# A change to a kernel

A Trainium2 kernel in Tile for eight cores. Each change is traced through the code before it is run; then its result is given, and at the end why.

## The reference

~~~python
import numpy as np
import jax
import jax.numpy as jnp
def _softmax(x, axis=-1):
    return jax.nn.softmax(x, axis=axis)
def _gelu(x):
    return jax.nn.gelu(x, approximate=True)
def _silu(x):
    return jax.nn.silu(x)
def _sigmoid(x):
    return jax.nn.sigmoid(x)
def _layernorm(x, axis=-1, eps=1e-05):
    m = jnp.mean(x, axis=axis, keepdims=True)
    v = jnp.var(x, axis=axis, keepdims=True)
    return (x - m) / jnp.sqrt(v + eps)
def _scatter_add(tgt, idx, src, axis=0):
    return tgt.at[idx].add(src)
def _segment_sum(src, seg, n):
    return jax.ops.segment_sum(src, seg, n)
kernel_name = 'mk_seq_postln_d1_jaxref_r4_4009cc'
def setup_float32(seed: int=0):
    np.random.seed(seed)
    _w = jnp.asarray
    def _L0_attn_setup():
        import jax, jax.numpy as jnp
        import numpy as np
        D_MODEL = 256
        NHEAD = 16
        HEAD_DIM = D_MODEL // NHEAD
        B, L = (4, 1024)
        LN_EPS = 1e-05
        def _retention(v, lam):
            def step(state, v_t):
                state = lam[None, :, None] * state + v_t
                return (state, state)
            v_l_first = jnp.swapaxes(v, 0, 1)
            init = jnp.zeros(v_l_first.shape[1:], dtype=v.dtype)
            _, states = jax.lax.scan(step, init, v_l_first)
            return jnp.swapaxes(states, 0, 1)
        key = jax.random.key(0)
        ks = jax.random.split(key, 8)
        x = jax.random.normal(ks[0], (B, L, D_MODEL), dtype=jnp.float32)
        sin = jnp.zeros((L, HEAD_DIM), dtype=jnp.float32)
        cos = jnp.zeros((L, HEAD_DIM), dtype=jnp.float32)
        decay = jax.random.uniform(ks[1], (NHEAD, 2, 1), dtype=jnp.float32)
        scale = 0.02
        Wq = jax.random.normal(ks[2], (D_MODEL, D_MODEL), dtype=jnp.float32) * scale
        Wv = jax.random.normal(ks[3], (D_MODEL, D_MODEL), dtype=jnp.float32) * scale
        Wo = jax.random.normal(ks[4], (D_MODEL, D_MODEL), dtype=jnp.float32) * scale
        Wg = jax.random.normal(ks[5], (D_MODEL, D_MODEL), dtype=jnp.float32) * scale
        ln_g = jnp.ones((D_MODEL,), dtype=jnp.float32)
        ln_b = jnp.zeros((D_MODEL,), dtype=jnp.float32)
        return {'x': x, 'sin': sin, 'cos': cos, 'decay': decay, 'Wq': Wq, 'Wv': Wv, 'Wo': Wo, 'Wg': Wg, 'ln_g': ln_g, 'ln_b': ln_b}
    _L0_attn_in = _L0_attn_setup()
    def _L0_ffn_setup():
        import jax, jax.numpy as jnp
        import numpy as np
        TOP_K = 2
        N_EXPERTS = 8
        key = jax.random.key(0)
        k_x, k_g, k_w1, k_w2 = jax.random.split(key, 4)
        B, S, d_in, d_hid, d_out, E = (8, 512, 256, 512, 256, N_EXPERTS)
        s_gate = float(np.sqrt(6.0 / (d_in + E)))
        s_w1 = float(np.sqrt(6.0 / (d_in + d_hid)))
        s_w2 = float(np.sqrt(6.0 / (d_hid + d_out)))
        x = jax.random.normal(k_x, (B, S, d_in), dtype=jnp.float32)
        gate_W = jax.random.uniform(k_g, (d_in, E), jnp.float32, -s_gate, s_gate)
        W1 = jax.random.uniform(k_w1, (E, d_in, d_hid), jnp.float32, -s_w1, s_w1)
        b1 = jnp.zeros((E, d_hid), jnp.float32)
        W2 = jax.random.uniform(k_w2, (E, d_hid, d_out), jnp.float32, -s_w2, s_w2)
        b2 = jnp.zeros((E, d_out), jnp.float32)
        return {'x': x, 'gate_W': gate_W, 'W1': W1, 'b1': b1, 'W2': W2, 'b2': b2}
    _L0_ffn_in = _L0_ffn_setup()
    _d = {'L0_attn_x': _L0_attn_in['x'], 'L0_attn_sin': _L0_attn_in['sin'], 'L0_attn_cos': _L0_attn_in['cos'], 'L0_attn_decay': _L0_attn_in['decay'], 'L0_attn_Wq': _L0_attn_in['Wq'], 'L0_attn_Wv': _L0_attn_in['Wv'], 'L0_attn_Wo': _L0_attn_in['Wo'], 'L0_attn_Wg': _L0_attn_in['Wg'], 'L0_attn_ln_g': _L0_attn_in['ln_g'], 'L0_attn_ln_b': _L0_attn_in['ln_b'], 'L0_ffn_gate_W': _L0_ffn_in['gate_W'], 'L0_ffn_W1': _L0_ffn_in['W1'], 'L0_ffn_b1': _L0_ffn_in['b1'], 'L0_ffn_W2': _L0_ffn_in['W2'], 'L0_ffn_b2': _L0_ffn_in['b2']}
    _x0 = _d['L0_attn_x']
    _d['L0_attn_x'] = jax.random.normal(jax.random.fold_in(jax.random.key(0), 1), (2, 4096, 256), dtype=_x0.dtype)
    del _x0
    return _d
def reference_float32(L0_attn_x, L0_attn_sin, L0_attn_cos, L0_attn_decay, L0_attn_Wq, L0_attn_Wv, L0_attn_Wo, L0_attn_Wg, L0_attn_ln_g, L0_attn_ln_b, L0_ffn_gate_W, L0_ffn_W1, L0_ffn_b1, L0_ffn_W2, L0_ffn_b2):
    def _L0_attn_ref(x, sin, cos, decay, Wq, Wv, Wo, Wg, ln_g, ln_b):
        import jax, jax.numpy as jnp
        import numpy as np
        D_MODEL = 256
        NHEAD = 16
        HEAD_DIM = D_MODEL // NHEAD
        B, L = (4, 1024)
        LN_EPS = 1e-05
        def _retention(v, lam):
            def step(state, v_t):
                state = lam[None, :, None] * state + v_t
                return (state, state)
            v_l_first = jnp.swapaxes(v, 0, 1)
            init = jnp.zeros(v_l_first.shape[1:], dtype=v.dtype)
            _, states = jax.lax.scan(step, init, v_l_first)
            return jnp.swapaxes(states, 0, 1)
        del sin, cos
        Bx, Lx, D = x.shape
        H = decay.shape[0]
        Dh = D // H
        q = (x @ Wq.T).reshape(Bx, Lx, H, Dh)
        v = (x @ Wv.T).reshape(Bx, Lx, H, Dh)
        lam = decay[:, 1, 0]
        state = _retention(v, lam)
        y = (q * state).reshape(Bx, Lx, D)
        mu = jnp.mean(y, axis=-1, keepdims=True)
        var = jnp.mean(jnp.square(y - mu), axis=-1, keepdims=True)
        y = (y - mu) * jax.lax.rsqrt(var + LN_EPS) * ln_g + ln_b
        gate = jax.nn.silu(x @ Wg.T)
        y = y * gate
        return y @ Wo.T
    def _L0_ffn_ref(x, gate_W, W1, b1, W2, b2):
        import jax, jax.numpy as jnp
        import numpy as np
        TOP_K = 2
        N_EXPERTS = 8
        E = W1.shape[0]
        d_in = x.shape[-1]
        d_out = W2.shape[-1]
        x_flat = x.reshape(-1, d_in)
        logits = x_flat @ gate_W
        gates = jax.nn.softmax(logits, axis=-1)
        tk_g, tk_i = jax.lax.top_k(gates, TOP_K)
        tk_g = tk_g / (jnp.sum(tk_g, axis=-1, keepdims=True) + 1e-08)
        cw = jnp.sum(jax.nn.one_hot(tk_i, E, dtype=x.dtype) * tk_g[..., None], axis=1)
        out = x_flat
        for e in range(E):
            h = jax.nn.relu(x_flat @ W1[e] + b1[e])
            out = out + cw[:, e:e + 1] * (h @ W2[e] + b2[e])
        return out.reshape(x.shape[:-1] + (d_out,))
    x = L0_attn_x
    x = _layernorm(x + _L0_attn_ref(x, L0_attn_sin, L0_attn_cos, L0_attn_decay, L0_attn_Wq, L0_attn_Wv, L0_attn_Wo, L0_attn_Wg, L0_attn_ln_g, L0_attn_ln_b), axis=-1)
    x = _layernorm(x + _L0_ffn_ref(x, L0_ffn_gate_W, L0_ffn_W1, L0_ffn_b1, L0_ffn_W2, L0_ffn_b2), axis=-1)
    return x
_drawn_inputs = setup_float32
def setup_float32(seed=0):
    import zlib
    import numpy as np
    out = dict(_drawn_inputs(seed))
    spreads = {'L0_attn_sin': (0.0, 0.1),
     'L0_attn_cos': (0.0, 0.1),
     'L0_attn_ln_g': (1.0, 0.6),
     'L0_attn_ln_b': (0.0, 0.57),
     'L0_ffn_b1': (0.0, 0.268),
     'L0_ffn_b2': (0.0, 0.1)}
    factors = {}
    for name, (base, spread) in spreads.items():
        noise = np.random.default_rng([zlib.crc32(name.encode()), seed]).standard_normal(out[name].shape)
        drawn = base * np.exp(spread * noise) if base else spread * noise
        out[name] = jnp.asarray(drawn.astype(out[name].dtype))
    for name, factor in factors.items():
        out[name] = (out[name] * factor).astype(out[name].dtype)
    return out
def setup_inputs():
    return {k: jnp.asarray(v).astype(jnp.bfloat16) for k, v in setup_float32(0).items()}
def reference(**inputs):
    out = reference_float32(**{k: v.astype(jnp.float32) for k, v in inputs.items()})
    return jax.tree.map(lambda v: v.astype(jnp.bfloat16), out)
~~~

## The kernel

This version passes the check below.

~~~python
import numpy as np
import ml_dtypes
import concourse.bass as bass
import concourse.libnrt as libnrt
import concourse.replica_groups as rgroups
from concourse import mybir
F = mybir.dt.float32
B = mybir.dt.bfloat16
I32 = mybir.dt.int32
U32 = mybir.dt.uint32
ACT = mybir.ActivationFunctionType
ALU = mybir.AluOpType
AX = mybir.AxisListType
C = 56
CP = 64
CH = [2, 2, 2, 2]
EPS = 1e-5
_A = [("id", 128), ("hm", 32), ("bit", 7), ("one", 1), ("e8", 8)]
_B = [("dg", 128), ("off", 128), ("tri", 128), ("io", 64), ("id2", 128)]
def _offsets(spec):
    o, n = {}, 0
    for k, w in spec:
        o[k] = slice(n, n + w)
        n += w
    return o, n
def _tables():
    p = np.arange(128)
    v = {
        "id": np.eye(128),
        "hm": np.stack([(j * 8 + p // 16)[:, None] == np.arange(16)[None] for j in range(2)], 1).reshape(128, 32),
        "bit": np.stack([((127 - p) >> b) & 1 for b in range(7)], 1),
        "one": np.full((128, 1), 1.0 / 256),
        "e8": np.tile(np.arange(8), (128, 1)),
        "dg": np.eye(128) - 1.0 / 256,
        "off": np.full((128, 128), -1.0 / 256),
        "tri": p[:, None] < p[None, :],
        "io": np.tile(np.where(np.arange(64) < C, np.arange(64) + 1, 300), (128, 1)),
        "id2": 2 * np.eye(128),
    }
    return [np.concatenate([np.asarray(v[k], np.float32) for k, _ in s], 1).astype(ml_dtypes.bfloat16) for s in (_A, _B)]
def _carry_masks():
    m = np.zeros((8, 128, 3, 8), np.float32)
    for r in range(8):
        for k in range(3):
            s = r % 4 - 1 - k
            if s >= 0:
                m[r, :, k, (r // 4) * 4 + s] = 1.0
    return m.reshape(8, 128 * 24)
def _phys(arm, r):
    return libnrt.logical_to_physical_core_id(arm.logical - arm.logical % 8 + r, arm.node_id_4)
def _mask(arm, s, r):
    return rgroups.get_dma_mask_from_physical(_phys(arm, s), _phys(arm, r))
def input_shard_spec():
    return {"L0_attn_x": ("core_a", ("core_b", "hbm"), None)}
def kernel(tc, ins, outs):
    nc = tc.nc
    V, S, G, T = nc.vector, nc.scalar, nc.gpsimd, nc.tensor
    x = ins["L0_attn_x"]
    out = outs[0]
    pid = nc.gpsimd.partition_id()
    spid = nc.sync.partition_id()
    ta, tb = _tables()
    ca_d = nc.inline_tensor(ta)
    cb_d = nc.inline_tensor(tb)
    msk_d = nc.inline_tensor(_carry_masks())
    (oa, na), (ob_, nb_) = _offsets(_A), _offsets(_B)
    N8 = len(CH)
    with tc.sbuf_pool(name="sb", bufs=1) as sb, tc.sbuf_pool(name="wk", bufs=3) as wk, \
            tc.psum_pool(name="ps", bufs=2) as ps:
        eall = sb.tile([128, 8, 2], F, name="eall")
        every = sb.tile([128, 8, 8 * 256], B, name="every")
        xt = sb.tile([128, 8, 256], B, name="xt")
        csa = sb.tile([128, na], B, name="csa")
        csb = sb.tile([128, nb_], B, name="csb")
        K = {k: csa[:, s] for k, s in oa.items()}
        K.update({k: csb[:, s] for k, s in ob_.items()})
        dec = sb.tile([128, 32], B, name="dec")
        wr = {n: sb.tile([128, 2, 256], B, name="r" + n) for n in ("Wv", "Wq", "Wg", "Wo")}
        rows = sb.tile([36, 128], B, name="rows")
        gw = sb.tile([128, 2, 8], B, name="gw")
        b2r = sb.tile([64, 256], B, name="b2r")
        G.memset(b2r[:], 0.0)
        cmask = sb.tile([128, 3, 8], F, name="cmask")
        W1 = sb.tile([128, 8, 2, 512], B, name="W1")
        W2 = sb.tile([128, 8, 4, 256], B, name="W2")
        def wload(eng, n):
            eng.dma_start(wr[n][:], ins["L0_attn_" + n][:].rearrange("(k p) d -> p k d", p=128))
        nc.sync.dma_start(dec[:], ins["L0_attn_decay"][:].rearrange("h a b -> (h a b)").unsqueeze(0).to_broadcast([128, 32]))
        nc.scalar.dma_start(csa[:], ca_d[:])
        nc.sync.dma_start(xt[:, 0:4], x[0, 0:512, :].rearrange("(b p) d -> p b d", p=128))
        nc.scalar.dma_start(xt[:, 4:8], x[0, 512:1024, :].rearrange("(b p) d -> p b d", p=128))
        wload(nc.sync, "Wv")
        warm = sb.tile([128, 1], F, name="warm")
        G.memset(warm[:], 0.0)
        S.activation(warm[:], warm[:], ACT.Tanh)
        wload(nc.scalar, "Wq")
        wload(nc.sync, "Wg")
        nc.scalar.dma_start(csb[:], cb_d[:])
        wload(nc.sync, "Wo")
        nc.sync.dma_start(rows[0:32], ins["L0_ffn_b1"][:].rearrange("e (c p) -> (e c) p", p=128))
        nc.sync.dma_start(rows[32:34], ins["L0_attn_ln_g"][:].rearrange("(c p) -> c p", p=128))
        nc.sync.dma_start(rows[34:36], ins["L0_attn_ln_b"][:].rearrange("(c p) -> c p", p=128))
        nc.sync.dma_start(gw[:], ins["L0_ffn_gate_W"][:].rearrange("(k p) e -> p k e", p=128))
        for b in range(2):
            nc.sync.dma_start(b2r[b * 32:b * 32 + 8], ins["L0_ffn_b2"][:])
        G.dma_start(cmask[:].rearrange("p a b -> p (a b)"), msk_d[bass.ds(pid, 1), :].rearrange("o (p c) -> (o p) c", p=128))
        ident = K["id"]
        mh = sb.tile([128, 1], F, name="mh")
        G.memset(mh[:], -0.5)
        def rsq(o, v, shp):
            V.tensor_scalar(o, v, EPS, None, ALU.add)
            G.tensor_tensor(o, o, mh[:].to_broadcast(shp), ALU.pow)
        lam0 = dec[:].rearrange("p (h a) -> p h a", a=2)[:, :, 1]
        sq = sb.tile([128, 10, 16], F, name="sq")
        fb = sb.tile([128, 7, 16], F, name="fb")
        R = sb.tile([128, 4, 16], F, name="R")
        Q = sb.tile([128, 8, 16], F, name="Q")
        Pb = sb.tile([128, 8, 16], B, name="Pb")
        bits = K["bit"].unsqueeze(2).to_broadcast([128, 7, 16])
        with tc.manual_schedule(engines={mybir.EngineType.DVE}):
            V.tensor_tensor(sq[:, 1], lam0, lam0, ALU.mult)
            V.tensor_copy(sq[:, 0], lam0)
            V.memset(Q[:, 7], 1.0)
            for b in range(1, 4):
                V.tensor_tensor(sq[:, b + 1], sq[:, b], sq[:, b], ALU.mult)
            V.scalar_tensor_tensor(fb[:, 0:4], sq[:, 0:4], 1.0, bits[:, 0:4], ALU.subtract, ALU.mult)
            V.tensor_tensor(sq[:, 5], sq[:, 4], sq[:, 4], ALU.mult)
            V.tensor_scalar(fb[:, 0:4], fb[:, 0:4], 1.0, None, ALU.add)
            V.tensor_tensor(sq[:, 6], sq[:, 5], sq[:, 5], ALU.mult)
            V.tensor_tensor(R[:, 0:2], fb[:, 0:2], fb[:, 2:4], ALU.mult)
            V.tensor_tensor(sq[:, 7], sq[:, 6], sq[:, 6], ALU.mult)
            V.scalar_tensor_tensor(fb[:, 4:7], sq[:, 4:7], 1.0, bits[:, 4:7], ALU.subtract, ALU.mult)
            V.tensor_tensor(sq[:, 8], sq[:, 7], sq[:, 7], ALU.mult)
            V.tensor_copy(Q[:, 6], sq[:, 7])
            V.tensor_scalar(fb[:, 4:7], fb[:, 4:7], 1.0, None, ALU.add)
            V.tensor_tensor(sq[:, 9], sq[:, 8], sq[:, 8], ALU.mult)
            V.tensor_tensor(Q[:, 4:6], Q[:, 6:8], sq[:, 8].unsqueeze(1).to_broadcast([128, 2, 16]), ALU.mult)
            V.tensor_tensor(R[:, 0:2], R[:, 0:2], fb[:, 4:6], ALU.mult)
            V.tensor_tensor(R[:, 2], R[:, 0], fb[:, 6], ALU.mult)
            V.tensor_tensor(Q[:, 0:4], Q[:, 4:8], sq[:, 9].unsqueeze(1).to_broadcast([128, 4, 16]), ALU.mult)
            V.tensor_tensor(R[:, 3], R[:, 1], R[:, 2], ALU.mult)
            V.tensor_tensor(Pb[:], Q[:], R[:, 3].unsqueeze(1).to_broadcast([128, 8, 16]), ALU.mult)
        lamc = sb.tile([128, 2], F, name="lamc")
        tmp16 = sb.tile([128, 2, 16], F, name="tmp16")
        hm = K["hm"].rearrange("p (j h) -> p j h", j=2)
        def cp(eng, dst, src):
            if eng is S:
                S.copy(dst, src)
            else:
                eng.tensor_copy(dst, src)
        def transposes(dst, srcs, eng, tag):
            p = ps.tile([128, 4, 128], B, name=tag, bufs=3 if tag == "fa" else 2)
            for i, s_ in enumerate(srcs):
                T.transpose(p[:, i], s_, ident)
            cp(eng, dst, p[:, 0:len(srcs)])
        xT = sb.tile([128, 2, 1024], B, name="xT")
        wT = {}
        def wtrans(n, eng):
            wT[n] = sb.tile([128, 2, 256], B, name="t" + n)
            transposes(wT[n][:].rearrange("p k (c q) -> p k c q", q=128).rearrange("p k c q -> p (k c) q"),
                       [wr[n][:, c, k * 128:k * 128 + 128] for k in range(2) for c in range(2)], eng, "ph")
        def xtrans(b0, eng, tag):
            transposes(xT[:, :, b0 * 128:b0 * 128 + 256].rearrange("p k (b q) -> p k b q", q=128),
                       [xt[:, b0 + b, k * 128:k * 128 + 128] for k in range(2) for b in range(2)], eng, tag)
        def transposes2(b0, eng, tag):
            p = ps.tile([128, 2, 2, 128], B, name=tag, bufs=3 if tag == "fa" else 2)
            for k in range(2):
                for b in range(2):
                    T.transpose(p[:, k, b], xt[:, b0 + b, k * 128:k * 128 + 128], ident)
            cp(eng, xT[:, :, b0 * 128:b0 * 128 + 256], p[:].rearrange("p k b q -> p k (b q)"))
        wtrans("Wv", S)
        zp = ps.tile([128, 2, 16], F, name="fa", bufs=3)
        for k in range(2):
            for j in range(8):
                T.matmul(zp[:, k], xt[:, j, k * 128:k * 128 + 128], Pb[:, j], start=j == 0, stop=j == 7)
        zb = sb.tile([128, 2, 16], B, name="zb")
        V.tensor_copy(zb[:], zp[:])
        ep = ps.tile([128, 2, 16], F, name="fa", bufs=3)
        for j in range(2):
            for k in range(2):
                T.matmul(ep[:, j], wT["Wv"][:, k, j * 128:j * 128 + 128], zb[:, k], start=k == 0, stop=k == 1)
        V.tensor_tensor(tmp16[:], ep[:], hm, ALU.mult)
        eloc = sb.tile([128, 2], F, name="eloc")
        V.tensor_reduce(eloc[:], tmp16[:], AX.X, ALU.add)
        with tc.collective(replica_groups=[list(range(8))], shared_outs=[eall[:], every[:]], sems=1 + N8) as cc:
            inc = cc.remote_dma_broadcast_einops(eall[:], eloc[:], remote_sem=cc.sems[0], repeat="R p f -> S p R f")
            cc.wait_inc(cc.sems[0], inc, acquire=[eall[:]])
            transposes2(0, V, "py")
            wtrans("Wq", S)
            wtrans("Wg", S)
            V.tensor_tensor(tmp16[:], hm, sq[:, 0].unsqueeze(1).to_broadcast([128, 2, 16]), ALU.mult)
            V.tensor_reduce(lamc[:], tmp16[:], AX.X, ALU.add)
            lk = sb.tile([128, 2], F, name="lk")
            V.tensor_tensor(tmp16[:], hm, sq[:, 9].unsqueeze(1).to_broadcast([128, 2, 16]), ALU.mult)
            V.tensor_reduce(lk[:], tmp16[:], AX.X, ALU.add)
            V.tensor_tensor(lk[:], lk[:], lk[:], ALU.mult)
            coef = sb.tile([128, 2, 8], F, name="coef")
            for j in range(2):
                V.scalar_tensor_tensor(coef[:, j], cmask[:, 2], lk[:, j:j + 1], cmask[:, 1], ALU.mult, ALU.add)
                V.scalar_tensor_tensor(coef[:, j], coef[:, j], lk[:, j:j + 1], cmask[:, 0], ALU.mult, ALU.add)
            ct = sb.tile([128, 2, 8], F, name="ct")
            V.tensor_tensor(ct[:], eall[:].rearrange("p r j -> p j r"), coef[:], ALU.mult)
            carry = sb.tile([128, 2], F, name="carry")
            V.tensor_reduce(carry[:], ct[:], AX.X, ALU.add)
            V.tensor_copy(W1[:, 0, 0, 0:2], eall[:, 0])
            with tc.manual_schedule(engines={mybir.EngineType.SP}):
                for e in range(0, 8, 2):
                    for k in range(2):
                        nc.sync.dma_start(W1[:, e:e + 2, k], ins["L0_ffn_W1"][e:e + 2, k * 128:k * 128 + 128, :].rearrange("e p h -> p e h"))
                    nc.sync.dma_start(W2[:, e:e + 2], ins["L0_ffn_W2"][e:e + 2].rearrange("e (c p) d -> p e c d", p=128))
            cols = sb.tile([128, 36], F, name="cols")
            pc = ps.tile([128, 4, 128], B, name="py")
            T.transpose(pc[:, 0, 0:36], rows[:], ident[0:36, 0:36])
            V.tensor_copy(cols[:], pc[:, 0, 0:36])
            gb = sb.tile([128, 4], F, name="gb")
            V.tensor_scalar(gb[:], cols[:, 32:36], 0.5, None, ALU.mult)
            nb1 = sb.tile([128, 32], F, name="nb1")
            G.tensor_scalar(nb1[:], cols[:, 0:32], -1.0, None, ALU.mult)
            WoG = sb.tile([128, 2, 264], B, name="WoG")
            WoB = sb.tile([128, 2, 264], B, name="WoB")
            po = ps.tile([128, 4, 128], B, name="ph")
            for k in range(2):
                for c in range(2):
                    T.transpose(po[:, k * 2 + c], wr["Wo"][:, c, k * 128:k * 128 + 128], ident)
            pg = ps.tile([128, 2, 8], F, name="py")
            for k in range(2):
                for c in range(2):
                    T.matmul(pg[:, k], wr["Wo"][:, c, k * 128:k * 128 + 128], gw[:, c], start=c == 0, stop=c == 1)
            for k in range(2):
                for (w, o) in ((WoG, 0), (WoB, 2)):
                    sc = gb[:, o + k:o + k + 1]
                    src = po[:, 2 * k:2 * k + 2].rearrange("p a b -> p (a b)")
                    if o == 0:
                        S.activation(w[:, k, 0:256], src, ACT.Copy, scale=sc)
                    else:
                        V.tensor_scalar(w[:, k, 0:256], src, sc, None, ALU.mult)
                    V.tensor_scalar(w[:, k, 256:264], pg[:, k], sc, None, ALU.mult)
            Ig = sb.tile([128, 2, 264], B, name="Ig")
            G.memset(Ig[:], 0.0)
            for k in range(2):
                G.tensor_copy(Ig[:, k, k * 128:k * 128 + 128], ident)
                G.tensor_copy(Ig[:, k, 256:264], gw[:, k])
            ones = sb.tile([128, 128], B, name="ones")
            G.memset(ones[:], -1.0)
            pe = ps.tile([128, 8], F, name="py")
            for k in range(2):
                T.matmul(pe[:], ones[:], gw[:, k], start=k == 0, stop=k == 1)
            gsn = sb.tile([128, 8], F, name="gsn")
            V.tensor_copy(gsn[:], pe[:])
            e8 = sb.tile([128, 8], F, name="e8")
            G.tensor_copy(e8[:], K["e8"])
            hTs = [sb.tile([128, 4, 2, CP], B, name="hT%d" % i) for i in range(8)]
            for e, h in enumerate(hTs):
                G.memset(h[:, :, :, C:], 0.0)
                G.tensor_copy(h[:, :, :, C], cols[:, e * 4:e * 4 + 4].unsqueeze(2).to_broadcast([128, 4, 2]))
            st = sb.tile([128, 2, 1024], F, name="st")
            D = [dict() for _ in CH]
            first = [sum(CH[:i]) for i in range(N8)]
            def pre(ci):
                d = D[ci]
                NB, b0 = CH[ci], first[ci]
                n = NB * 128
                ts = slice(b0 * 128, b0 * 128 + n)
                tg = "py" if ci % 2 else "ph"
                if ci:
                    transposes2(b0, S, tg)
                pgt = ps.tile([128, 2, n], F, name=tg)
                for j in range(2):
                    for k in range(2):
                        T.matmul(pgt[:, j], wT["Wg"][:, k, j * 128:j * 128 + 128], xT[:, k, ts], start=k == 0, stop=k == 1)
                g2 = sb.tile([128, 2, n], B, name="g2_%d" % ci)
                th = wk.tile([128, 2, n], B, name="th")
                S.activation(th[:], pgt[:], ACT.Tanh, scale=0.5)
                V.scalar_tensor_tensor(g2[:], th[:], 1.0, pgt[:], ALU.add, ALU.mult)
                cx = sb.tile([128, NB, 264], F, name="cx_%d" % ci)
                for b in range(NB):
                    pb = ps.tile([128, 264], F, name=tg)
                    for j in range(2):
                        T.matmul(pb[:], xT[:, j, (b0 + b) * 128:(b0 + b) * 128 + 128], Ig[:, j], start=j == 0, stop=False)
                    for j in range(2):
                        T.matmul(pb[:], g2[:, j, b * 128:b * 128 + 128], WoB[:, j], start=False, stop=j == 1)
                    S.copy(cx[:, b], pb[:])
                d.update(g2=g2, cx=cx)
            def front(ci):
                d = D[ci]
                NB, b0 = CH[ci], first[ci]
                n = NB * 128
                ts = slice(b0 * 128, b0 * 128 + n)
                g2, cx = d["g2"], d["cx"]
                def proj(w):
                    p = ps.tile([128, 2, n], F, name="fa", bufs=3)
                    for j in range(2):
                        for k in range(2):
                            T.matmul(p[:, j], wT[w][:, k, j * 128:j * 128 + 128], xT[:, k, ts], start=k == 0, stop=k == 1)
                    return p
                y = wk.tile([128, 2, n], B, name="y")
                z1 = wk.tile([128, 2, n], B, name="z1")
                sy = wk.tile([128, 2, n], B, name="sy")
                pv = proj("Wv")
                for j in range(2):
                    ini = carry[:, j:j + 1] if ci == 0 else st[:, j, b0 * 128 - 1:b0 * 128]
                    V.tensor_tensor_scan(st[:, j, ts], lamc[:, j:j + 1].to_broadcast([128, n]), pv[:, j], ini, ALU.mult, ALU.add)
                pq = proj("Wq")
                V.tensor_tensor(y[:], pq[:], st[:, :, ts], ALU.mult)
                pcn = ps.tile([128, 2, n], F, name="fa", bufs=3)
                for j in range(2):
                    for k in range(2):
                        T.matmul(pcn[:, j], K["dg"] if k == j else K["off"], y[:, k], start=k == 0, stop=k == 1)
                S.activation(sy[:], pcn[:], ACT.Square)
                V.tensor_tensor(z1[:], pcn[:], g2[:], ALU.mult)
                pst = ps.tile([128, NB], F, name="fa", bufs=3)
                for b in range(NB):
                    for j in range(2):
                        T.matmul(pst[:, b:b + 1], sy[:, j, b * 128:b * 128 + 128], K["one"], start=j == 0, stop=j == 1)
                ry = wk.tile([128, NB], F, name="ry")
                rsq(ry[:], pst[:], [128, NB])
                r = wk.tile([128, NB, 264], F, name="r")
                mv = wk.tile([128, NB, 2], F, name="mv")
                lg = wk.tile([128, NB, 8], F, name="lg")
                for b in range(NB):
                    bs = slice(b * 128, b * 128 + 128)
                    pa = ps.tile([128, 264], F, name="fa", bufs=3)
                    for j in range(2):
                        T.matmul(pa[:], z1[:, j, bs], WoG[:, j], start=j == 0, stop=j == 1)
                    V.scalar_tensor_tensor(r[:, b], pa[:], ry[:, b:b + 1], cx[:, b], ALU.mult, ALU.add)
                    bst = wk.tile([128, V.BN_STATS_DIM], F, name="bst")
                    V.bn_stats(bst[:], r[:, b, 0:256])
                    V.bn_aggr(mv[:, b], bst[:])
                    V.scalar_tensor_tensor(lg[:, b], gsn[:], mv[:, b, 0:1], r[:, b, 256:264], ALU.mult, ALU.add)
                r1 = wk.tile([128, NB], F, name="r1")
                rsq(r1[:], mv[:, :, 1], [128, NB])
                m8 = wk.tile([128, NB, 8], F, name="m8")
                i8 = wk.tile([128, NB, 8], U32, name="i8")
                for b in range(NB):
                    V.max_with_indices(m8[:, b], i8[:, b], lg[:, b])
                ix = wk.tile([128, NB, 2], F, name="ix")
                V.tensor_copy(ix[:], i8[:, :, 0:2])
                M = wk.tile([128, NB, 2, 8], F, name="M")
                V.tensor_tensor(M[:], e8[:].unsqueeze(1).unsqueeze(1).to_broadcast([128, NB, 2, 8]),
                                ix[:].unsqueeze(3).to_broadcast([128, NB, 2, 8]), ALU.is_equal)
                mk = wk.tile([128, NB, 8], B, name="mk")
                V.tensor_tensor(mk[:], M[:, :, 0], M[:, :, 1], ALU.add)
                prk = ps.tile([128, NB, 8], F, name="fa", bufs=3)
                T.matmul(prk[:].rearrange("p a b -> p (a b)"), K["tri"], mk[:].rearrange("p a b -> p (a b)"), start=True, stop=True)
                rkb = wk.tile([128, NB, 8], B, name="rkb")
                V.scalar_tensor_tensor(rkb[:], prk[:], 1.0, mk[:], ALU.add, ALU.mult)
                nm = wk.tile([128, NB], F, name="nm")
                V.scalar_tensor_tensor(nm[:], mv[:, :, 0], -1.0, r1[:], ALU.mult, ALU.mult)
                x1 = wk.tile([128, NB, 256], B, name="x1")
                for b in range(NB):
                    S.activation(x1[:, b], r[:, b, 0:256], ACT.Identity, bias=nm[:, b:b + 1], scale=r1[:, b:b + 1])
                bc8 = lambda a: a.unsqueeze(2).to_broadcast([128, NB, 8])
                d8 = wk.tile([128, NB, 8], F, name="d8")
                V.tensor_tensor(d8[:], m8[:], m8[:, :, 0:1].to_broadcast([128, NB, 8]), ALU.subtract)
                V.tensor_tensor(d8[:], d8[:], bc8(r1[:]), ALU.mult)
                ex = wk.tile([128, NB, 8], F, name="ex")
                S.activation(ex[:], d8[:], ACT.Exp)
                Z = wk.tile([128, NB], F, name="Z")
                V.tensor_reduce(Z[:], ex[:], AX.X, ALU.add)
                den = wk.tile([128, NB], F, name="den")
                V.scalar_tensor_tensor(den[:], Z[:], 1e-8, ex[:, :, 0], ALU.mult, ALU.add)
                V.tensor_tensor(den[:], den[:], ex[:, :, 1], ALU.add)
                V.reciprocal(den[:], den[:])
                w12 = wk.tile([128, NB, 2], F, name="w12")
                V.tensor_tensor(w12[:], ex[:, :, 0:2], den[:].unsqueeze(2).to_broadcast([128, NB, 2]), ALU.mult)
                V.tensor_tensor(M[:], M[:], w12[:].unsqueeze(3).to_broadcast([128, NB, 2, 8]), ALU.mult)
                cw = wk.tile([128, NB, 8], F, name="cw")
                V.tensor_tensor(cw[:], M[:, :, 0], M[:, :, 1], ALU.add)
                Sw = wk.tile([128, NB, 8, CP], B, name="Sw")
                XS = [wk.tile([128, 8, NB, C], B, name="XS%d" % k) for k in range(2)]
                io = K["io"].unsqueeze(1).to_broadcast([128, 8, CP])
                ST = wk.tile([128, NB, 4, 128], B, name="ST")
                for b in range(NB):
                    Sd = wk.tile([128, 8, CP], B, name="Sd")
                    V.tensor_tensor(Sd[:], io, rkb[:, b].unsqueeze(2).to_broadcast([128, 8, CP]), ALU.is_equal)
                    for k in range(2):
                        px = ps.tile([128, 8, C], F, name="fa", bufs=3)
                        T.matmul(px[:], x1[:, b, k * 128:k * 128 + 128], Sd[:, :, 0:C], start=True, stop=True)
                        cp(S if k or b else V, XS[k][:, :, b], px[:])
                    G.tensor_tensor(Sw[:, b], Sd[:], cw[:, b].unsqueeze(2).to_broadcast([128, 8, CP]), ALU.mult)
                G.tensor_copy(Sw[:, :, :, C], cw[:])
                cwb = wk.tile([128, NB, 32], B, name="cwb")
                G.memset(cwb[:], 0.0)
                G.tensor_copy(cwb[:, :, 0:8], cw[:])
                d.update(x1=x1, XS=XS, Sw=Sw, cwb=cwb, ST=ST)
            def scatter(ci):
                d = D[ci]
                NB = CH[ci]
                for b in range(NB):
                    transposes(d["ST"][:, b], [d["Sw"][:, b, 2 * q:2 * q + 2].rearrange("p a b -> p (a b)") for q in range(4)], S, "fa")
                pct = ps.tile([32 * NB, 128], B, name="fa", bufs=3)
                T.transpose(pct[:], d["cwb"][:].rearrange("p a b -> p (a b)"), ident)
                d["cwT"] = wk.tile([32 * NB, 128], B, name="cwT")
                S.copy(d["cwT"][:], pct[:])
            def experts(ci):
                d = D[ci]
                NB = CH[ci]
                ye = wk.tile([128, 4, NB, 256], B, name="ye")
                d["ye"] = ye
                w = NB * C
                def second(q):
                    py = ps.tile([128, NB, 256], F, name="py")
                    for b in range(NB):
                        for c in range(4):
                            for i in range(2):
                                T.matmul(py[i * 64:i * 64 + 64, b], hTs[2 * q + i][:, c, b], W2[:, 2 * q + i, c], start=c == 0, stop=c == 3)
                    S.copy(ye[:, q], py[:])
                for q in range(4):
                    for i in range(2):
                        e = 2 * q + i
                        hT = hTs[e]
                        ph = ps.tile([128, 4, w], F, name="ph")
                        for c in range(4):
                            for k in range(2):
                                T.matmul(ph[:, c], W1[:, e, k, c * 128:c * 128 + 128], d["XS"][k][:, e].rearrange("p a b -> p (a b)"), start=k == 0, stop=k == 1)
                        V.tensor_tensor(hT[:, :, 0:NB, 0:C], ph[:].rearrange("p c (b s) -> p c b s", s=C),
                                        nb1[:, e * 4:e * 4 + 4].unsqueeze(2).unsqueeze(3).to_broadcast([128, 4, NB, C]), ALU.max)
                    if q:
                        second(q - 1)
                second(3)
            def combine(ci):
                d = D[ci]
                NB, b0 = CH[ci], first[ci]
                ob = wk.tile([128, NB, 256], B, name="ob")
                d["ob"] = ob
                mv2 = wk.tile([128, NB, 2], F, name="mv2")
                po2 = ps.tile([128, NB, 256], F, name="po", bufs=1)
                for b in range(NB):
                    T.matmul(po2[:, b], K["id2"], d["x1"][:, b], start=True, stop=False)
                    T.matmul(po2[:, b], d["cwT"][b * 32:b * 32 + 32], b2r[b * 32:b * 32 + 32], start=False, stop=False)
                    for q in range(4):
                        T.matmul(po2[:, b], d["ST"][:, b, q], d["ye"][:, q, b], start=False, stop=q == 3)
                    bst = wk.tile([128, V.BN_STATS_DIM], F, name="bst2")
                    V.bn_stats(bst[:], po2[:, b])
                    V.bn_aggr(mv2[:, b], bst[:])
                r2 = wk.tile([128, NB], F, name="r2")
                rsq(r2[:], mv2[:, :, 1], [128, NB])
                nm2 = wk.tile([128, NB], F, name="nm2")
                V.scalar_tensor_tensor(nm2[:], mv2[:, :, 0], -1.0, r2[:], ALU.mult, ALU.mult)
                for b in range(NB):
                    S.activation(ob[:, b], po2[:, b], ACT.Identity, bias=nm2[:, b:b + 1], scale=r2[:, b:b + 1])
            def send(ci):
                d = D[ci]
                NB, b0 = CH[ci], first[ci]
                ob = d["ob"]
                cs = slice(b0 * 256, (b0 + NB) * 256)
                sem = cc.sems[1 + ci]
                for arm in tc.SwitchCoreId([mybir.EngineType.Pool], n=128):
                    rk_ = arm.logical % 8
                    if rk_:
                        a = libnrt.CoreAddress.from_physical(_phys(arm, 0))
                        cc.remote_dma(every[:, rk_, cs], ob[:].rearrange("p a b -> p (a b)"), remote_sem=sem,
                                      pid=a.pnc, routing_id=a.rid, dma_engine_mask=_mask(arm, rk_, 0))
                    else:
                        cc.wait_entry_barrier(synchronizes=[])
                        tot = sum(bin(_mask(arm, s, 0)).count("1") for s in range(1, 8))
                        cc.wait_inc(sem, tot, acquire=[every[:, :, cs]])
                with tc.If(spid == 0):
                    for r_ in range(8):
                        t0 = (r_ % 4) * 1024 + b0 * 128
                        src = every[:, r_, cs].rearrange("p (b d) -> p b d", d=256) if r_ else ob[:]
                        nc.sync.dma_start(out[r_ // 4, t0:t0 + NB * 128, :].rearrange("(b p) d -> p b d", p=128), src)
            pre(0)
            front(0)
            pre(1)
            scatter(0)
            pre(2)
            front(1)
            pre(3)
            experts(0)
            front(2)
            scatter(1)
            combine(0)
            experts(1)
            front(3)
            scatter(2)
            send(0)
            combine(1)
            experts(2)
            scatter(3)
            send(1)
            combine(2)
            experts(3)
            send(2)
            combine(3)
            send(3)
~~~

## The check

Each version is built for the chip and then run in the instruction-level simulator with its race detector on. The run must end, and the outputs must be finite and agree with the reference within bounds. A version can fail by a data race, a semaphore race, a deadlock, NaN or inf, wrong values, a read of memory that it has not written, or a refusal by the build. The simulator fills memory that was never written with NaN and refuses most reads of bytes that still belong to an earlier tile. Tile gives a tile its slot at its first write; tiles of one tag take their slots in the order in which the code first writes them, while other ready work may be reordered; a deadlock over slots is found when the kernel is built.

## Change 1, to the kernel above

~~~diff
--- before.py
+++ after.py
@@ -1,3 +1,4 @@
+import itertools
 import numpy as np
 import ml_dtypes
 import concourse.bass as bass
@@ -198,16 +199,6 @@
             for j in range(2):
                 V.scalar_tensor_tensor(coef[:, j], cmask[:, 2], lk[:, j:j + 1], cmask[:, 1], ALU.mult, ALU.add)
                 V.scalar_tensor_tensor(coef[:, j], coef[:, j], lk[:, j:j + 1], cmask[:, 0], ALU.mult, ALU.add)
-            ct = sb.tile([128, 2, 8], F, name="ct")
-            V.tensor_tensor(ct[:], eall[:].rearrange("p r j -> p j r"), coef[:], ALU.mult)
-            carry = sb.tile([128, 2], F, name="carry")
-            V.tensor_reduce(carry[:], ct[:], AX.X, ALU.add)
-            V.tensor_copy(W1[:, 0, 0, 0:2], eall[:, 0])
-            with tc.manual_schedule(engines={mybir.EngineType.SP}):
-                for e in range(0, 8, 2):
-                    for k in range(2):
-                        nc.sync.dma_start(W1[:, e:e + 2, k], ins["L0_ffn_W1"][e:e + 2, k * 128:k * 128 + 128, :].rearrange("e p h -> p e h"))
-                    nc.sync.dma_start(W2[:, e:e + 2], ins["L0_ffn_W2"][e:e + 2].rearrange("e (c p) d -> p e c d", p=128))
             cols = sb.tile([128, 36], F, name="cols")
             pc = ps.tile([128, 4, 128], B, name="py")
             T.transpose(pc[:, 0, 0:36], rows[:], ident[0:36, 0:36])
@@ -256,15 +247,25 @@
             st = sb.tile([128, 2, 1024], F, name="st")
             D = [dict() for _ in CH]
             first = [sum(CH[:i]) for i in range(N8)]
+            carry = sb.tile([128, 2], F, name="carry")
+            def recv_carry():
+                ct = sb.tile([128, 2, 8], F, name="ct")
+                V.tensor_tensor(ct[:], eall[:].rearrange("p r j -> p j r"), coef[:], ALU.mult)
+                V.tensor_reduce(carry[:], ct[:], AX.X, ALU.add)
+                V.tensor_copy(W1[:, 0, 0, 0:2], eall[:, 0])
+                for e in range(0, 8, 2):
+                    for k in range(2):
+                        nc.sync.dma_start(W1[:, e:e + 2, k], ins["L0_ffn_W1"][e:e + 2, k * 128:k * 128 + 128, :].rearrange("e p h -> p e h"))
+                    nc.sync.dma_start(W2[:, e:e + 2], ins["L0_ffn_W2"][e:e + 2].rearrange("e (c p) d -> p e c d", p=128))
             def pre(ci):
                 d = D[ci]
                 NB, b0 = CH[ci], first[ci]
                 n = NB * 128
                 ts = slice(b0 * 128, b0 * 128 + n)
-                tg = "py" if ci % 2 else "ph"
                 if ci:
-                    transposes2(b0, S, tg)
-                pgt = ps.tile([128, 2, n], F, name=tg)
+                    transposes2(b0, S, "fa")
+                    yield
+                pgt = ps.tile([128, 2, n], F, name="fa", bufs=3)
                 for j in range(2):
                     for k in range(2):
                         T.matmul(pgt[:, j], wT["Wg"][:, k, j * 128:j * 128 + 128], xT[:, k, ts], start=k == 0, stop=k == 1)
@@ -272,15 +273,17 @@
                 th = wk.tile([128, 2, n], B, name="th")
                 S.activation(th[:], pgt[:], ACT.Tanh, scale=0.5)
                 V.scalar_tensor_tensor(g2[:], th[:], 1.0, pgt[:], ALU.add, ALU.mult)
-                cx = sb.tile([128, NB, 264], F, name="cx_%d" % ci)
-                for b in range(NB):
-                    pb = ps.tile([128, 264], F, name=tg)
+                d["g2"] = g2
+                d["cx"] = cx = sb.tile([128, NB, 264], F, name="cx_%d" % ci)
+                yield
+                for b in range(NB):
+                    pb = ps.tile([128, 264], F, name="fa", bufs=3)
                     for j in range(2):
                         T.matmul(pb[:], xT[:, j, (b0 + b) * 128:(b0 + b) * 128 + 128], Ig[:, j], start=j == 0, stop=False)
                     for j in range(2):
                         T.matmul(pb[:], g2[:, j, b * 128:b * 128 + 128], WoB[:, j], start=False, stop=j == 1)
                     S.copy(cx[:, b], pb[:])
-                d.update(g2=g2, cx=cx)
+                    yield
             def front(ci):
                 d = D[ci]
                 NB, b0 = CH[ci], first[ci]
@@ -300,20 +303,24 @@
                 for j in range(2):
                     ini = carry[:, j:j + 1] if ci == 0 else st[:, j, b0 * 128 - 1:b0 * 128]
                     V.tensor_tensor_scan(st[:, j, ts], lamc[:, j:j + 1].to_broadcast([128, n]), pv[:, j], ini, ALU.mult, ALU.add)
+                yield
                 pq = proj("Wq")
                 V.tensor_tensor(y[:], pq[:], st[:, :, ts], ALU.mult)
+                yield
                 pcn = ps.tile([128, 2, n], F, name="fa", bufs=3)
                 for j in range(2):
                     for k in range(2):
                         T.matmul(pcn[:, j], K["dg"] if k == j else K["off"], y[:, k], start=k == 0, stop=k == 1)
                 S.activation(sy[:], pcn[:], ACT.Square)
                 V.tensor_tensor(z1[:], pcn[:], g2[:], ALU.mult)
+                yield
                 pst = ps.tile([128, NB], F, name="fa", bufs=3)
                 for b in range(NB):
                     for j in range(2):
                         T.matmul(pst[:, b:b + 1], sy[:, j, b * 128:b * 128 + 128], K["one"], start=j == 0, stop=j == 1)
                 ry = wk.tile([128, NB], F, name="ry")
                 rsq(ry[:], pst[:], [128, NB])
+                yield
                 r = wk.tile([128, NB, 264], F, name="r")
                 mv = wk.tile([128, NB, 2], F, name="mv")
                 lg = wk.tile([128, NB, 8], F, name="lg")
@@ -327,6 +334,7 @@
                     V.bn_stats(bst[:], r[:, b, 0:256])
                     V.bn_aggr(mv[:, b], bst[:])
                     V.scalar_tensor_tensor(lg[:, b], gsn[:], mv[:, b, 0:1], r[:, b, 256:264], ALU.mult, ALU.add)
+                    yield
                 r1 = wk.tile([128, NB], F, name="r1")
                 rsq(r1[:], mv[:, :, 1], [128, NB])
                 m8 = wk.tile([128, NB, 8], F, name="m8")
@@ -340,6 +348,7 @@
                                 ix[:].unsqueeze(3).to_broadcast([128, NB, 2, 8]), ALU.is_equal)
                 mk = wk.tile([128, NB, 8], B, name="mk")
                 V.tensor_tensor(mk[:], M[:, :, 0], M[:, :, 1], ALU.add)
+                yield
                 prk = ps.tile([128, NB, 8], F, name="fa", bufs=3)
                 T.matmul(prk[:].rearrange("p a b -> p (a b)"), K["tri"], mk[:].rearrange("p a b -> p (a b)"), start=True, stop=True)
                 rkb = wk.tile([128, NB, 8], B, name="rkb")
@@ -370,54 +379,53 @@
                 XS = [wk.tile([128, 8, NB, C], B, name="XS%d" % k) for k in range(2)]
                 io = K["io"].unsqueeze(1).to_broadcast([128, 8, CP])
                 ST = wk.tile([128, NB, 4, 128], B, name="ST")
+                Sds = []
                 for b in range(NB):
                     Sd = wk.tile([128, 8, CP], B, name="Sd")
                     V.tensor_tensor(Sd[:], io, rkb[:, b].unsqueeze(2).to_broadcast([128, 8, CP]), ALU.is_equal)
+                    Sds.append(Sd)
+                for b in range(NB):
+                    G.tensor_tensor(Sw[:, b], Sds[b][:], cw[:, b].unsqueeze(2).to_broadcast([128, 8, CP]), ALU.mult)
+                G.tensor_copy(Sw[:, :, :, C], cw[:])
+                cwb = wk.tile([128, NB, 32], B, name="cwb")
+                G.memset(cwb[:], 0.0)
+                G.tensor_copy(cwb[:, :, 0:8], cw[:])
+                d.update(x1=x1, XS=XS, ST=ST)
+                yield
+                for b in range(NB):
+                    Sd = Sds[b]
                     for k in range(2):
                         px = ps.tile([128, 8, C], F, name="fa", bufs=3)
                         T.matmul(px[:], x1[:, b, k * 128:k * 128 + 128], Sd[:, :, 0:C], start=True, stop=True)
                         cp(S if k or b else V, XS[k][:, :, b], px[:])
-                    G.tensor_tensor(Sw[:, b], Sd[:], cw[:, b].unsqueeze(2).to_broadcast([128, 8, CP]), ALU.mult)
-                G.tensor_copy(Sw[:, :, :, C], cw[:])
-                cwb = wk.tile([128, NB, 32], B, name="cwb")
-                G.memset(cwb[:], 0.0)
-                G.tensor_copy(cwb[:, :, 0:8], cw[:])
-                d.update(x1=x1, XS=XS, Sw=Sw, cwb=cwb, ST=ST)
-            def scatter(ci):
-                d = D[ci]
-                NB = CH[ci]
-                for b in range(NB):
-                    transposes(d["ST"][:, b], [d["Sw"][:, b, 2 * q:2 * q + 2].rearrange("p a b -> p (a b)") for q in range(4)], S, "fa")
+                    yield
+                for b in range(NB):
+                    transposes(ST[:, b], [Sw[:, b, 2 * q:2 * q + 2].rearrange("p a b -> p (a b)") for q in range(4)], S, "fa")
+                    yield
                 pct = ps.tile([32 * NB, 128], B, name="fa", bufs=3)
-                T.transpose(pct[:], d["cwb"][:].rearrange("p a b -> p (a b)"), ident)
+                T.transpose(pct[:], cwb[:].rearrange("p a b -> p (a b)"), ident)
                 d["cwT"] = wk.tile([32 * NB, 128], B, name="cwT")
                 S.copy(d["cwT"][:], pct[:])
-            def experts(ci):
-                d = D[ci]
-                NB = CH[ci]
-                ye = wk.tile([128, 4, NB, 256], B, name="ye")
-                d["ye"] = ye
+                yield
+            def first_layer(ci, e):
+                d, NB = D[ci], CH[ci]
+                if e == 0:
+                    d["ye"] = wk.tile([128, 4, NB, 256], B, name="ye")
                 w = NB * C
-                def second(q):
-                    py = ps.tile([128, NB, 256], F, name="py")
-                    for b in range(NB):
-                        for c in range(4):
-                            for i in range(2):
-                                T.matmul(py[i * 64:i * 64 + 64, b], hTs[2 * q + i][:, c, b], W2[:, 2 * q + i, c], start=c == 0, stop=c == 3)
-                    S.copy(ye[:, q], py[:])
-                for q in range(4):
-                    for i in range(2):
-                        e = 2 * q + i
-                        hT = hTs[e]
-                        ph = ps.tile([128, 4, w], F, name="ph")
-                        for c in range(4):
-                            for k in range(2):
-                                T.matmul(ph[:, c], W1[:, e, k, c * 128:c * 128 + 128], d["XS"][k][:, e].rearrange("p a b -> p (a b)"), start=k == 0, stop=k == 1)
-                        V.tensor_tensor(hT[:, :, 0:NB, 0:C], ph[:].rearrange("p c (b s) -> p c b s", s=C),
-                                        nb1[:, e * 4:e * 4 + 4].unsqueeze(2).unsqueeze(3).to_broadcast([128, 4, NB, C]), ALU.max)
-                    if q:
-                        second(q - 1)
-                second(3)
+                ph = ps.tile([128, 4, w], F, name="ph")
+                for c in range(4):
+                    for k in range(2):
+                        T.matmul(ph[:, c], W1[:, e, k, c * 128:c * 128 + 128], d["XS"][k][:, e].rearrange("p a b -> p (a b)"), start=k == 0, stop=k == 1)
+                V.tensor_tensor(hTs[e][:, :, 0:NB, 0:C], ph[:].rearrange("p c (b s) -> p c b s", s=C),
+                                nb1[:, e * 4:e * 4 + 4].unsqueeze(2).unsqueeze(3).to_broadcast([128, 4, NB, C]), ALU.max)
+            def second_layer(ci, q):
+                d, NB = D[ci], CH[ci]
+                py = ps.tile([128, NB, 256], F, name="py")
+                for b in range(NB):
+                    for c in range(4):
+                        for i in range(2):
+                            T.matmul(py[i * 64:i * 64 + 64, b], hTs[2 * q + i][:, c, b], W2[:, 2 * q + i, c], start=c == 0, stop=c == 3)
+                S.copy(d["ye"][:, q], py[:])
             def combine(ci):
                 d = D[ci]
                 NB, b0 = CH[ci], first[ci]
@@ -433,12 +441,15 @@
                     bst = wk.tile([128, V.BN_STATS_DIM], F, name="bst2")
                     V.bn_stats(bst[:], po2[:, b])
                     V.bn_aggr(mv2[:, b], bst[:])
+                    yield
                 r2 = wk.tile([128, NB], F, name="r2")
                 rsq(r2[:], mv2[:, :, 1], [128, NB])
+                yield
                 nm2 = wk.tile([128, NB], F, name="nm2")
                 V.scalar_tensor_tensor(nm2[:], mv2[:, :, 0], -1.0, r2[:], ALU.mult, ALU.mult)
                 for b in range(NB):
                     S.activation(ob[:, b], po2[:, b], ACT.Identity, bias=nm2[:, b:b + 1], scale=r2[:, b:b + 1])
+                yield
             def send(ci):
                 d = D[ci]
                 NB, b0 = CH[ci], first[ci]
@@ -460,27 +471,45 @@
                         t0 = (r_ % 4) * 1024 + b0 * 128
                         src = every[:, r_, cs].rearrange("p (b d) -> p b d", d=256) if r_ else ob[:]
                         nc.sync.dma_start(out[r_ // 4, t0:t0 + NB * 128, :].rearrange("(b p) d -> p b d", p=128), src)
-            pre(0)
-            front(0)
-            pre(1)
-            scatter(0)
-            pre(2)
-            front(1)
-            pre(3)
-            experts(0)
-            front(2)
-            scatter(1)
-            combine(0)
-            experts(1)
-            front(3)
-            scatter(2)
-            send(0)
-            combine(1)
-            experts(2)
-            scatter(3)
-            send(1)
-            combine(2)
-            experts(3)
-            send(2)
-            combine(3)
-            send(3)
+            def step(g, n=1):
+                for _ in range(n):
+                    if next(g, g) is g:
+                        return False
+                return True
+            def drain(g):
+                while step(g):
+                    pass
+            E = mybir.EngineType
+            with tc.manual_schedule(engines={E.PE, E.DVE, E.Activation, E.Pool, E.SP}):
+                pres = [pre(i) for i in range(N8)]
+                fronts = [front(i) for i in range(N8)]
+                drain(pres[0])
+                recv_carry()
+                fill = itertools.chain(pres[1], pres[2], fronts[1], pres[3], fronts[2], fronts[3])
+                while step(fronts[0]):
+                    step(fill)
+                todo = []
+                lag = None
+                seq = [(ci, q) for ci in range(N8) for q in range(4)]
+                for ci, q in seq:
+                    if q == 0 and ci:
+                        drain(pres[ci])
+                        drain(fronts[ci])
+                    for i in range(2):
+                        first_layer(ci, 2 * q + i)
+                        step(fill)
+                    if lag:
+                        second_layer(*lag)
+                        if lag[1] == 3:
+                            todo.append(combine(lag[0]))
+                            todo.append(lag[0])
+                    lag = (ci, q)
+                    step(fill)
+                    if todo and isinstance(todo[0], int):
+                        send(todo.pop(0))
+                    if todo and not isinstance(todo[0], int):
+                        if not step(todo[0]):
+                            todo.pop(0)
+                second_layer(*lag)
+                drain(combine(lag[0]))
+                send(lag[0])
~~~

### Trace

1. The diff, hunk by hunk.
 - `import itertools` is added.
 - The `ct`/`carry`/W1/W2 load block leaves its place. Its small `manual_schedule` over SP goes with it.
 - `recv_carry()` now holds that block: `eall`, `coef`, `carry`, `W1`, `W2`.
 - `pre` becomes a generator. Its PSUM tiles move from `py`/`ph` to `fa`, and `d["g2"]` and `d["cx"]` are set early.
 - `front` becomes a generator. `scatter` is folded into it, and the two `Sd` tiles are kept in `Sds`.
 - `experts` is split into `first_layer` and `second_layer` (tags `ph`, `py`, `ye`, `hTs`).
 - `combine` becomes a generator (tags `po`, `ob`, `mv2`). `send` is unchanged.
 - A driver under one `manual_schedule` of five engines replaces the flat call list.

2. PSUM banks. `fa` has 3, `ph` 2, `py` 2 and `po` 1, which makes 8. The largest `fa` tiles are `[128,2,256]` F at 2048 bytes, one bank. `px` is 8·56·4 = 1792 bytes and `pb` is 1056. All fit one bank, and no new tag appears.

3. Is an `fa` tile ever held across a yield, so that fixed order could lock? In `pre`, `transposes2` copies out before its yield, and `pgt` is read by the Tanh and by the multiply into `g2` before the next. `pb` is copied before its yield. In `front`, `pv` is scanned, `pq` multiplied, `pcn` squared and multiplied, `pst` read by `rsq`, `pa`, `prk` and `px` consumed, and the transposes and `pct` copied, each inside its own segment. Every reader is therefore issued before the generator is left.

4. Yield counts, from the indentation.
 - `pre(0)`: 3. `pre(1..3)`: 4 each.
 - `front`: pv, pq, pcn, pst, pa twice, mk, routing, px twice (the yield is in the `b` loop, after the `k` loop), ST twice, cwT. That is 13.
 - `combine`: two in the `b` loop, one after `rsq`, one at the end. That is 4, so the fifth `step` returns False.

5. Start-up. `while step(fronts[0]): step(fill)` gives 13 fill steps: `pre(1)` 4, `pre(2)` 4, `front(1)` 5. `front(1)` starts after step 9 of `front(0)`, and the `st` columns it starts from were written in step 1. `pre(1)` has set `g2` and `cx` by then. `carry` is written by `recv_carry()` before the scan that reads it.

6. Main loop. Each (ci, q) makes three fill steps, so 12 per chunk. ci=0 runs `front(1)` steps 6–13 and the 4 of `pre(3)`. ci=1 runs `front(2)` steps 1–12, and `drain(fronts[2])` supplies the 13th at (2,0). ci=2 runs `front(3)` steps 1–12, and the 13th comes at (3,0). `XS` and `cwT` are ready before each chunk's use.

7. Do the three-slot `wk` tags lock with four chunks? `x1` of chunk 3 is first written in step 8 of `front(3)`, at (2,2). It needs chunk 0's slot, whose last reader is the second `b` matmul of `combine(0)`. That is issued at (1,1) by the count in step 8, so it comes earlier. `ST` of chunk 3 is written at (2,3), `cwT` at (3,0) and `ye` at (3,1), all later than (1,1). `Sd` takes two slots per chunk, and chunk 1's second `Sd` reuses a slot that `front(0)` has finished with. `hTs[0]` is rewritten at (1,0), long after `second_layer(0,0)` at (0,1). No cycle over slots appears in issue order.

8. The `todo` list, run by hand.
 - (1,0): lag is (0,3), so `second_layer(0,3)`; append combine(0) and 0; combine(0) step 1.
 - (1,1) step 2, (1,2) step 3, (1,3) step 4.
 - (2,0): append combine(1) and 1; the fifth step of combine(0) is False; pop. List: [0, c1, 1].
 - (2,1): `send(0)`, then c1 step 1. (2,2) step 2, (2,3) step 3.
 - (3,0): append combine(2) and 2; c1 step 4.
 - (3,1): c1 False; pop. List: [1, c2, 2].
 - (3,2): `send(1)`; c2 step 1.
 - (3,3): c2 step 2.
 The loop ends with [c2, 2] still in `todo`.

9. Is the remainder run afterwards? The tail is `second_layer(*lag)`, `drain(combine(lag[0]))`, `send(lag[0])`, with lag = (3,3). It touches chunk 3 only. Nothing after the loop reads `todo`. `combine(2)` stops after its two `bn_aggr` calls: its `rsq`, `nm2` and the activations into `ob` are never issued, and `send(2)` is never called.

10. Consequence. Only `send` writes `out`. For ci=2, `b0` is 4, so `t0 = (r_ % 4) * 1024 + 512` with 256 rows for each of eight ranks. Rows 512–767 of every 1024-row block, 2048 of 8192 rows, get no store. Sends 0, 1 and 3 cover rows 0–511 and 768–1023. The unsent output memory was never written, so it holds the simulator's NaN fill.

11. Could something stop the run sooner? `cc.sems[3]` has neither increments nor a wait, so nobody waits on it. `po2` of chunk 3 needs the sole `po` slot; chunk 2's issued accessors are its matmuls and `bn_stats`, all earlier, so the slot comes free. `ob` is written for chunks 0, 1 and 3 only, three tiles in three slots. Chunk 2's unwritten `ob` is read by no instruction, which argues against a refused read.

12. Remaining order. `V.tensor_copy(W1[:, 0, 0, 0:2], eall[:, 0])` still precedes the W1 loads, as a tracked write-after-write. On Pool, rank 0's waits need only the other ranks' sends, which come at the same points of their own programs. GpSimd's new place in the order gives it no PSUM operand except through `rsq(ry[:], pst[:], ...)`, where VectorE reads the PSUM and GpSimd works on `ry`.

13. Weighing. One fault is certain on every schedule: chunk 2 is never finished or stored. No race, slot cycle or illegal operand was found ahead of it. The run should end, with NaN in a quarter of the output rows. Had the output buffer held zeros, it would be wrong values instead; the stated NaN fill favours the former.

Verdict before the run: it produces NaN or inf (chance of passing: 3 in 100).

### Result

The version gave wrong values.

~~~text
AssertionError: relative error 5.000135e-01 > 2e-2
assert 0.5000135458472579 < 0.02
~~~

## Trying a fix

Step 9 found this fault. The relative error 0.50001 against the bound 0.02 fits sqrt(1/4) = 0.5: chunk 2, one quarter of the rows, contributes nothing, its rows likely reading as zeros. The tail must run what `todo` still holds before chunk 3's `combine`.

~~~diff
--- before.py
+++ after.py
@@ -512,4 +512,9 @@
                             todo.pop(0)
                 second_layer(*lag)
+                for g in todo:
+                    if isinstance(g, int):
+                        send(g)
+                    else:
+                        drain(g)
                 drain(combine(lag[0]))
                 send(lag[0])
~~~

The list ends as the half-run `combine(2)` followed by 2, so the loop finishes `ob` and then calls `send(2)`. `po` is released before `combine(3)` takes it. The `ob` tiles now number four over three slots; chunk 3 reuses chunk 0's, whose send was issued at (2,1). Every earlier chunk passed the same path without a report, so only a slot or ordering fault special to the tail remains as a risk. Chance of passing: 93 in 100.

The patched version passed the check.

The pass confirms that the unfinished `todo` was the only fault the check could find; the patched version was not run on a chip. The patch cures it: chunk 2 is normalised and sent. It keeps the whole change and adds only instructions that were missing; the barrier wait and the `cc.wait_inc` that come with them are those that every `send` has. Taking two steps of `combine` in each trip would also empty the list, by the count, with `send(2)` at (3,3); no run tested that.

## Why change 1 failed

A generator's body runs only as far as it is stepped, and the driver frees a `combine` only on the step after its fourth yield, so one step per (ci, q) does not fit the last chunk but one into the loop. The replaced flat list called `combine(2)` and `send(2)` outright. A chip (not run) would be harmed too: by the failing code, no instruction writes chunk 2's output rows.

The trace in hindsight. Steps 8 to 10 reach the real cause, and their counts hold on recount. What fails is the end of step 10, "so it holds the simulator's NaN fill", repeated in step 13. It carried the stated NaN fill for unwritten memory over to the external output `out` without anything that says how that buffer starts. The run gave a finite error instead, so the missing rows were finite and likely zero. Step 13 named this alternative and chose against it. The printed code could not settle the buffer's first contents, but it did show that no instruction reads chunk 2's missing `ob` or those rows, so nothing on the way could meet NaN.

Step 12 is loose on "On Pool, rank 0's waits". By default `cc.wait_inc` executes nothing on Pool; it holds this core's later accesses to `every[:, :, cs]`, here the SP DMAs that copy from it to `out`. The patched version passed with this order unchanged.

To carry over. When a flat call list becomes generators stepped by a loop, run the work list to the last trip and see that whatever remains is drained. Output rows left without a store may show up as finite wrong values, here a relative error of sqrt(missing fraction), and not as NaN.
